# A change to a kernel

A Trainium2 kernel in raw Bass. Each change is traced through the code before it is run; then its result is given, and at the end why.

## The inputs

From the reference program:

~~~python
kernel_name = 'mk_seq_postln_d1_jaxref_r4_970e31'
~~~

The reference program's inputs, by name, type and shape:

~~~text
L0_attn_x: float32 [4, 1024, 256]
L0_attn_Wq: float32 [256, 16, 64]
L0_attn_bq: float32 [16, 64]
L0_attn_Wk: float32 [256, 16, 64]
L0_attn_bk: float32 [16, 64]
L0_attn_Wv: float32 [256, 16, 64]
L0_attn_bv: float32 [16, 64]
L0_attn_Wo: float32 [16, 64, 256]
L0_attn_bo: float32 [256]
L0_ffn_w_ln1: float32 [256]
L0_ffn_w_ln2: float32 [256]
L0_ffn_W_kvd: float32 [256, 64]
L0_ffn_W_qd: float32 [256, 64]
L0_ffn_W_ku: float32 [64, 128]
L0_ffn_W_qu: float32 [64, 128]
L0_ffn_W_vu: float32 [64, 256]
L0_ffn_W_ropeq: float32 [64, 128]
L0_ffn_W_ropek: float32 [256, 128]
L0_ffn_W_o: float32 [256, 256]
L0_ffn_Wg_s: float32 [256, 256]
L0_ffn_Wu_s: float32 [256, 256]
L0_ffn_Wd_s: float32 [256, 256]
L0_ffn_Wg_r: float32 [7, 256, 256]
L0_ffn_Wu_r: float32 [7, 256, 256]
L0_ffn_Wd_r: float32 [7, 256, 256]
L0_ffn_W_router: float32 [256, 7]
L0_ffn_routing_bias: float32 [7]
~~~

## The kernel

This version passes the check below. Parts that the changes do not touch are left out, as marked.

~~~python
from collections import namedtuple
from contextlib import ExitStack
import concourse.bass as bass
import concourse.mybir as mybir
import numpy as np
ALU = mybir.AluOpType
ACT = mybir.ActivationFunctionType
AX = mybir.AxisListType
F32 = mybir.dt.float32
BF16 = mybir.dt.bfloat16
F32R = mybir.dt.float32r
P = 128
U32, I32 = mybir.dt.uint32, mybir.dt.int32
B, S, D = 4, 1024, 256
DC = D // P
ST = S // P
HALF = 512
NH = S // HALF
HEADS, HD = 16, 64
PAIRS = HEADS * HD // P
LN_EPS = 1e-5
Z_EPS = 1e-6
DMA = 16
def linear_attention(nc, x, Wq, bq, Wk, bk, Wv, bv, Wo, bo, x1):
# ... lines 25 to 40 left out
    with ExitStack() as ctx:
# ... lines 42 to 45 left out
        def sem(name):
            return ctx.enter_context(nc.semaphore(name))
# ... lines 48 to 50 left out
        ident = sb("ident1", [P, P])
# ... lines 52 to 91 left out
        const_ready, pick_step = sem("const_ready"), sem("pick_step")
# ... lines 93 to 110 left out
        def _(sp):
# ... lines 112 to 117 left out
            for dst, v, landed in ((bq_c, bq, q_in), (bv_c, bv, o_in)):
                sp.dma_start(dst[:], v.rearrange("(a b) m -> (b m) a", b=2),
                             allow_slow_non_contiguous=True).then_inc(landed, DMA)
# ... lines 121 to 136 left out
        def _(pool):
            pool.memset(ident[:], 0.0).then_inc(const_ready, 1)
# ... lines 139 to 153 left out
            for part in range(2):
                for i in range(2):
                    cols = pick[:, :, :, HD * i:HD * i + HD]
                    pool.wait_ge(pick_step, 6 + 2 * part + i)
# ... lines 158 to 160 left out
            def batch(b, last):
                pool.wait_ge(r_in, b * DMA + DMA)
                pool.tensor_tensor(res[:], res[:], bo_b[:].unsqueeze(1).broadcast_to([P, ST, D]),
                                   ALU.add).then_inc(r_ready, 1)
                pool.wait_ge(mv_ready, b * ST + ST)
                pool.tensor_tensor(ve[:], mv[:, :, 1], eps[:], ALU.add).then_inc(rs_step, 1)
# ... lines 167 to 172 left out
        def _(act):
            act.sem_inc(q_free, 2)
            def k_exp(b):
                for n in range(KN):
                    act.wait_ge(a_used, b * AN + (TK + n + 1))
                    nc.scalar.activation(ke[:, n % 4, :], ku[:, n % 4, :], ACT.Exp, bias=neg1[:]).then_inc(e_ready, 1)
                    if isinstance(b, int) and b == 0 and n == KN // 2:
                        act.wait_ge(q_in, 2 * DMA)
                        nc.scalar.copy(wq_hi[:], wq).then_inc(w_hi_ready, 1)
            act.wait_ge(k_in, 2 * DMA)
            nc.scalar.copy(wk_hi[:], wk).then_inc(w_hi_ready, 1)
# ... lines 184 to 187 left out
            def batch(b, last):
# ... lines 189 to 195 left out
                for s in range(STEPS):
# ... lines 197 to 201 left out
                    if 0 <= s - 2 < PAIRS:
# ... lines 203 to 205 left out
                        nc.scalar.copy(kvT[HD:P, p % 2, HD:P], psV[HD:P, HD:P]).then_inc(kvt_ready, 1)
                act.wait_ge(x_used, b * XN + (XP + X_OF[("kx", PAIRS - 1)] + 1))
                flat = ksb[:].rearrange("p a h -> p (a h)")
                for i in range(2):
                    rows = slice(HD * i, HD * i + HD)
                    for first in (i, HEADS + i):
                        nc.scalar.copy(flat[rows, first:first + 34 * (PAIRS - 1) + 1:34], kx[rows, :, D]).then_inc(ksb_ready, 1)
# ... lines 213 to 218 left out
        def _(dve):
            dve.sem_inc(qe_free, 4)
            def turned_x(b):
                for n in range(TK):
                    dve.wait_ge(a_ready, b * AN + (n + 1))
                    cols, src = slice(n * 256, (n + 1) * 256), psA[n % 2][:].rearrange("p (c t) -> p c t", c=DC)
                    dve.tensor_copy(xT_hi[:, :, cols], src).then_inc(xh_ready, 1)
                    dve.wait_ge(xh_ready, b * TK + (n + 1))
                    dve.tensor_tensor(xT_lo[:, :, cols], src, xT_hi[:, :, cols], ALU.subtract).then_inc(a_used, 1)
            turned_x(0)
            dve.wait_ge(k_in, 2 * DMA)
            dve.tensor_scalar(bk1[:], bk1[:], 1.0, None, ALU.add).then_inc(bias_ready, 1)
            dve.wait_ge(w_hi_ready, 1)
            dve.tensor_tensor(wk_lo[:], wk, wk_hi[:], ALU.subtract).then_inc(w_lo_ready, 1)
            dve.wait_ge(bias_ready, 1)
            def other_weights():
                dve.wait_ge(w_hi_ready, 2)
                dve.tensor_tensor(wq_lo[:], wq, wq_hi[:], ALU.subtract).then_inc(w_lo_ready, 1)
                dve.tensor_scalar(bq1_c[:], bq_c[:], 1.0, None, ALU.add).then_inc(bias_ready, 1)
                dve.wait_ge(o_in, 4 * DMA)
                dve.wait_ge(const_ready, 9)
                for i in range(2):
                    rows = slice(HD * i, HD * i + HD)
                    dve.tensor_copy(bvr[rows, :, HD * i:HD * i + HD],
                                    bv_c[rows, :].unsqueeze(2).broadcast_to([HD, PAIRS, HD])).then_inc(bias_ready, 1)
            def scale_q(b, n):
                half, p = n // PAIRS, n % PAIRS
                cols = qf[:, p, half * HALF:(half + 1) * HALF]
                dve.wait_ge(zb_ready, b * KN + (n + 1))
                dve.tensor_tensor(cols, cols, psQ[n % 2][:], ALU.mult).then_inc(scaled, 1)
            def k_features(b, z_of=None):
# ... lines 250 to 256 left out
                for n in range(KN):
# ... lines 258 to 260 left out
                    cols = slice((n % NH) * HALF, (n % NH + 1) * HALF)
                    dve.tensor_tensor(ku[:, n % 4, :], psA[(TK + n) % 2][:], bk1[:, cols], ALU.add).then_inc(a_used, 1)
# ... lines 263 to 273 left out
            def batch(b, last):
                for n in range(KN):
                    p, half = n // NH, n % NH
# ... lines 277 to 279 left out
                for i, (what, p) in enumerate(ring_x[:2 * PAIRS]):
# ... lines 281 to 283 left out
                    else:
                        dve.scalar_tensor_tensor(mm[:, p, :], bvwo[:, p, :], kx[:, p, D:XW], psX[i % 2][:, 0:D],
                                                 ALU.mult, ALU.add).then_inc(x_used, 1)
# ... lines 287 to 290 left out
                dve.tensor_scalar(den[:], psV[:, 0:HALF // 2], Z_EPS, None, ALU.add).then_inc(z_step, 1)
# ... lines 292 to 296 left out
                dve.scalar_tensor_tensor(zc[:], z_hi[:].bitcast(F32), lo_rows[:], z[:], ALU.mult, ALU.add).then_inc(zc_ready, 1)
# ... lines 298 to 306 left out
                for t in range(ST + 2):
                    if t < ST:
                        i = X_OF[("out", t)]
                        dve.wait_ge(x_ready, b * XN + (XP + i + 1))
                        dve.tensor_tensor(h[:, t, :], psX[i % 2][:, 0:D], res[:, t, :], ALU.add).then_inc(x_used, 1)
# ... lines 312 to 330 left out
        def _(pe):
# ... lines 332 to 348 left out
            def spread_z(b, n):
                half, p = n // PAIRS, n % PAIRS
# ... lines 351 to 358 left out
            def k_product(b, z_of=None):
                for n in range(KN):
                    s, half = n // NH, n % NH
                    pe.wait_ge(a_used, b * AN + max(TK + n - 1, TK if n == 0 else 0))
                    tok, cols = slice(s * P, (s + 1) * P), slice(half * HALF, (half + 1) * HALF)
                    product(psA[(TK + n) % 2][:], lambda c: xT_hi[:, c, tok], lambda c: xT_lo[:, c, tok],
                            lambda c: wk_hi[:, c, cols], lambda c: wk_lo[:, c, cols]).then_inc(a_ready, 1)
# ... lines 366 to 376 left out
            def batch(b, last_batch):
                for n in range(KN):
                    p, half = n // NH, n % NH
# ... lines 380 to 448 left out
QK_ROWS = 96
RMS_EPS = 1e-5
VW = 32
Latent = namedtuple("Latent", "sync gpsimd scalar vector tensor act_rel dve_rel l_ready")
Softmax = namedtuple("Softmax", "sync gpsimd scalar vector tensor load_first prepare")
def latent_projections(nc, x1, w_ln1, W_kvd, W_qd, W_ku, W_qu, W_vu, W_ropeq, W_ropek, rope, qp, kp, v_dram, ctx, ring_ctx, spare):
# ... lines 455 to 460 left out
    def sem(name):
        return ctx.enter_context(nc.semaphore("lp_" + name))
    ident = sb("ident2", [P, P])
# ... lines 464 to 470 left out
    cos, sin = sb("cos", [P, S]), sb("sin", [P, S])
    xin, xn = sb("xin", [P, ST, D]), sb("xn", [P, ST, D])
    ssq, rms, rn = sb("ssq", [P, ST]), sb("rms", [P, ST]), sb("rn", [P, ST])
    inv_d, half, eps = sb("inv_d", [P, ST]), sb("half", [P, ST]), sb("eps2", [P, ST])
    xT = sb("xnT", [P, DC, S])
    lat = sb("lat", [P, S])
    rot = sb("rot", [P, 2, S])
    r1 = spare[:, 0:2].rearrange("p a h t -> p (a h t)").rearrange("p (j s) -> p j s", s=S)
    t1, t2 = (spare[:, 2, 2 * i:2 * i + 2].rearrange("p h t -> p (h t)") for i in range(2))
    part = sb("part", [P, 4, 3, S], BF16)
    vs = sb("vs", [P, NG, ST, GH, VW])
    ring = [ring_ctx.enter_context(nc.psum_tensor(f"lp_ps{i}", [P, S], F32)) for i in range(4)]
# ... lines 483 to 485 left out
    const_ready, w_ready = sem("const2_ready"), sem("w2_ready")
# ... lines 487 to 490 left out
    def sync(sp, early):
# ... lines 492 to 496 left out
        for i, (rows, w) in enumerate(((slice(0, LAT), W_ku), (slice(LAT, P), W_qu), (slice(LAT, P), W_ropeq))):
# ... lines 498 to 500 left out
        for i, table in enumerate((cos, sin)):
            sp.dma_start(table[:], rope[i].unsqueeze(1).broadcast_to([ROPE_W, MH, S])).then_inc(w_in, DMA)
# ... lines 503 to 509 left out
        def batch(b, last):
            def store(j):
                dst = (kp, kp, qp, qp)[j]
                rows = slice(P * (j % 2), P * (j % 2) + P)
                sp.wait_ge(l_ready, b * 4 + (j + 1))
                for i in range(3):
                    sp.dma_start(dst[b, i, rows, :], part[:, j, i, :]).then_inc(part_out[j], DMA)
# ... lines 517 to 522 left out
            store(Q)
            store(QR)
        load_x(1)
        with sp.Fori(0, B - 2) as b:
            batch(b, False)
# ... lines 528 to 536 stand in the diff
    def gpsimd(pool, early):
        pool.memset(w_v[:], 0.0).then_inc(const_ready, 1)
        pool.memset(w_up[:], 0.0).then_inc(const_ready, 1)
        pool.memset(ident[:], 0.0).then_inc(const_ready, 1)
        pool.memset(inv_d[:], 1.0 / D).then_inc(const_ready, 1)
        pool.memset(half[:], 0.5).then_inc(const_ready, 1)
# ... lines 543 to 546 left out
        pool.affine_select(out=ident[:], in_=ident[:], compare_op=ALU.not_equal, fill=1.0, base=0,
                           pattern=[[-1, P]], channel_multiplier=1).then_inc(const_ready, 1)
        def norm(b):
# ... lines 550 to 552 left out
            pool.tensor_tensor(rms[:], rms[:], half[:], ALU.pow).then_inc(rms_step, 1)
            pool.wait_ge(rms_step, b * 3 + 2)
            pool.tensor_tensor(rms[:], rms[:], eps[:], ALU.add).then_inc(rms_step, 1)
        def batch(b, last):
            for j in range(4):
# ... lines 558 to 560 left out
                pool.tensor_tensor(part[:, j, 2, :], r1[:, j, :], part[:, j, 1, :], ALU.subtract).then_inc(l_ready, 1)
        norm(0)
        early(pool)
# ... lines 564 to 566 left out
    def scalar(act):
# ... lines 568 to 571 left out
        def transposed(b):
            for i in range(2):
                act.wait_ge(pe_done, b * PEN + (i + 1))
                nc.scalar.copy(xT[:, :, i * HALF:(i + 1) * HALF],
# ... lines 576 to 579 left out
        def high(b, j, src):
            act.wait_ge(part_out[j], b * PARTS + 1)
            nc.scalar.copy(part[:, j, 0, :], src).then_inc(h_ready, 1)
        def batch(b, last):
            act.wait_ge(pe_done, b * PEN + (PE0 + LATENT + 1))
            nc.scalar.copy(lat[:], ring[3][:]).then_inc(act_rel, 1)
# ... lines 586 to 593 left out
            for i in range(2):
                act.wait_ge(pe_done, b * PEN + (PE0 + VAL0 + i + 1))
                nc.scalar.copy(vs[:, :, 4 * i:4 * i + 4, :, 0:MHD],
# ... lines 597 to 606 left out
    def vector(dve):
# ... lines 608 to 618 left out
        for i, rows in enumerate((slice(0, LAT), slice(LAT, P), slice(LAT, P))):
# ... lines 620 to 622 left out
        def normalise(b):
# ... lines 624 to 626 left out
            if not (isinstance(b, int) and b == 0):
# ... lines 628 to 631 left out
        def rotate(b, i, use):
            src = ring[use % 3]
            dve.wait_ge(pe_done, b * PEN + (PE0 + use + 1))
            dve.tensor_tensor(t1, src[:], cos[:], ALU.mult).then_inc(rope_step, 1)
            dve.tensor_tensor(t2[0:64, :], src[64:P, :], sin[0:64, :], ALU.mult)
            dve.tensor_tensor(t2[64:P, :], src[0:64, :], sin[64:P, :], ALU.mult).then_inc(dve_rel, 1)
            dve.wait_ge(rope_step, b * 2 + (i + 1))
            dve.wait_ge(dve_rel, b * 4 + (2 if i == 0 else 5))
            dve.tensor_tensor(rot[:, i, :], t1, t2, ALU.add).then_inc(rot_ready, 1)
        def split(b, j, src, rel):
            dve.wait_ge(h_ready, b * 4 + (j + 1))
            dve.wait_ge(part_out[j], b * PARTS + 1)
            dve.tensor_tensor(r1[:, j, :], src, part[:, j, 0, :], ALU.subtract).then_inc(rel, 1)
        def middle(b, j):
            dve.tensor_copy(part[:, j, 1, :], r1[:, j, :]).then_inc(m_ready, 1)
# ... lines 647 to 666 left out
    def tensor(pe):
        pe.wait_ge(const_ready, 9)
        def transposes(b, first):
            pe.wait_ge(xn_ready, b * ST + ST)
            for i in range(2):
                if not first:
# ... lines 673 to 676 left out
                for c in range(DC):
                    for s in range(4):
                        at = c * HALF + s * P
                        last = pe.transpose(ring[(TR0 + i) % 3][:, at:at + P], xn[:, 4 * i + s, c * P:(c + 1) * P], ident[:])
# ... lines 681 to 683 left out
        def project(use, pairs):
            for h in range(NH):
                cols = slice(h * HALF, (h + 1) * HALF)
                for i, (w, src) in enumerate(pairs):
                    last = pe.matmul(ring[3 if use == LATENT else use % 3][:, cols], w, src[:, cols], start=i == 0, stop=i == len(pairs) - 1)
# ... lines 689 to 715 left out
def rope_table():
    inv = (1.0 / np.float32(10000.0) ** (np.arange(0, ROPE_W, 2, dtype=np.float32) / np.float32(ROPE_W))).astype(np.float32)
    angle = np.arange(S, dtype=np.float32)[None, :] * np.concatenate([inv, inv])[:, None]
    sign = np.where(np.arange(ROPE_W) < ROPE_W // 2, -1, 1).astype(np.float32)[:, None]
    return np.stack([np.cos(angle), np.sin(angle) * sign]).astype(np.float32)
GH = 4
NG = MH // GH
HI, MID, LO = range(3)
ROWS = QK_ROWS + 3
NEG = -3.0e38
Y_UNITS = [(i, jj, part) for i in range(ST) for part in range(i // 4 + 1) for jj in range(GH // 2)]
Y_STEPS = [(0, i) for i in range(4)] + [(1, i) for i in range(ST)]
def softmax_attention(nc, qp, kp, v_dram, y_dram, slots, ctx, pt, latent):
# ... lines 729 to 734 stand in the diff
        return ctx.enter_context(nc.sbuf_tensor("sm_" + name, shape, dt))
    def sem(name):
        return ctx.enter_context(nc.semaphore("sm_" + name))
    def bank(name, n=None):
        return ctx.enter_context(nc.psum_tensor("sm_" + name, [P, HALF] if n is None else [P, n, HALF], F32))
    qs = [sb(f"qs{i}", [ROWS, GH, S], BF16) for i in range(NG)]
    ks = [sb(f"ks{i}", [ROWS, GH, S], BF16) for i in range(NG)]
    vp = [sb(f"vp{i}", [P, ST, GH * VW]) for i in range(NG)]
    ident = sb("ident3", [P, P], BF16)
    mask = sb("mask", [P, P], BF16)
    mask_t = sb("mask_t", [P, P], BF16)
    zero = sb("zero", [P, GH * ST])
    clear = sb("clear", [P, D])
    ones = sb("ones", [ROWS - QK_ROWS, S], BF16)
    mx = [sb(f"mx{i}", [P, 2, ST, GH]) for i in range(2)]
    neg = [sb(f"neg{i}", [P, GH * ST]) for i in range(2)]
    rem = [sb(f"rem{i}", [P, GH * ST]) for i in range(2)]
    nb = [sb(f"nb{i}", [P, 3, GH * ST], BF16) for i in range(2)]
    mt = [sb(f"mt{i}", [QK_ROWS, P], BF16) for i in range(2)]
    yb = [sb(f"yb{i}", [P, HALF]) for i in range(2)]
    psB = [bank("psS0"), bank("psS1")]
    psA = [bank("psMax0", 2)]
    psB += [bank("psS2")]
    psO = bank("psO")
# ... lines 759 to 765 stand in the diff
    max_ready, max_used = sem("max_ready"), sem("max_used")
    mx_ready, neg_step = sem("mx_ready"), sem("neg_step")
    mt_ready, mt_copied = sem("mt_ready"), sem("mt_copied")
# ... lines 769 to 780 stand in the diff
            f = src[b, part].rearrange("(d h) t -> d h t", h=MH)[:, GH * g:GH * g + GH, :]
            if n == 1:
                return f.rearrange("d h t -> d (h t)")
            if same:
                return f.rearrange("d h t -> d (h t)").unsqueeze(0).broadcast_to([n, MHD, GH * S])
            return src[b, part:part + n].rearrange("c (d h) t -> c d h t", h=MH)[:, :, GH * g:GH * g + GH, :]\
                .rearrange("c d h t -> c d (h t)")
        for dst, src, same in ((qs[g], qp, True), (ks[g], kp, False)):
            for lo, n, part in ((0, 3, HI), (48, 2, MID if same else HI), (80, 1, LO if same else HI)):
                sp.dma_start(dst[lo:lo + 16 * n].rearrange("p h t -> p (h t)"),
                             rows(src, part, n, same)).then_inc(load_in[g], DMA)
        sp.dma_start(vp[g][:], v_dram[b, :, g * ST * GH * VW:(g + 1) * ST * GH * VW].rearrange("t (i c) -> t i c", i=ST)).then_inc(load_in[g], DMA)
    def sync(sp):
# ... lines 794 to 800 stand in the diff
                             src[part * 32:(part + 1) * 32, :]).then_inc(m_in, DMA)
        def store_y(b, g, qh):
            sp.wait_ge(y_copied, at(b, g, 2, qh + 1))
            sp.sem_inc(y_turn, 1)
            sp.dma_start(y_dram[b, qh, g], yb[qh][:]).then_inc(y_out[qh], DMA)
        def group(b, g, last):
            if not (last and g == NG - 1):
                sp.wait_ge(pv_done, at(b, g, SN, 3))
            if not (last and g > 0):
                load(sp, b, g + 3)
# ... lines 811 to 818 left out
        for rows in slots:
            n_rows = rows.shape[0] // P
            sp.dma_start(rows.rearrange("(n p) d -> p n d", p=P),
                         clear[:].unsqueeze(1).broadcast_to([P, n_rows, D])).then_inc(cleared, DMA)
# ... lines 823 to 827 left out
    def prepare(pool):
        pool.memset(clear[:], 0.0).then_inc(clear_ready, 1)
        pool.memset(zero[:], 0.0).then_inc(const_ready, 1)
        pool.memset(ident[:], 0.0).then_inc(const_ready, 1)
        pool.memset(mask[:], 0.0).then_inc(const_ready, 1)
        pool.memset(mask_t[:], 0.0).then_inc(const_ready, 1)
        pool.wait_ge(const_ready, 4)
        pool.affine_select(out=ident[:], in_=ident[:], compare_op=ALU.not_equal, fill=1.0, base=0,
                           pattern=[[-1, P]], channel_multiplier=1).then_inc(const_ready, 1)
        pool.affine_select(out=mask[:], in_=mask[:], compare_op=ALU.is_ge, fill=NEG, base=0,
                           pattern=[[-1, P]], channel_multiplier=1).then_inc(const_ready, 1)
# ... lines 839 to 860 stand in the diff
        for b in range(B - 1):
            for g in range(NG):
                group(b, g, False)
        for g in range(NG):
            group(B - 1, g, True)
    def vector(dve):
        dve.sem_inc(max_used, 2)
        def unit(b, g, u):
# ... lines 869 to 875 stand in the diff
                              AX.X, ALU.max).then_inc(max_used, 1)
            if u == UN - 1:
                dve.wait_ge(max_used, at(b, g, UN, UN + 2))
                dve.tensor_tensor(mx[par][:, 0, 4:ST], mx[par][:, 0, 4:ST], mx[par][:, 1, 4:ST],
                                  ALU.max).then_inc(mx_ready, 1)
# ... lines 881 to 884 left out
        def group(b, g, last):
            for k in range(SN):
                ahead, us = (1, (12 + 2 * k, 13 + 2 * k)) if k < 6 else (2, (2 * k - 12, 2 * k - 11))
                if not (last and g + ahead >= NG):
                    for u in us:
                        unit(b, g + ahead, u)
        for b in range(B - 1):
            for g in range(NG):
                group(b, g, False)
        for g in range(NG):
            group(B - 1, g, True)
    def scalar(act):
        act.wait_ge(latent.l_ready, 4 * B)
# ... lines 898 to 914 stand in the diff
                n = HALF * (qh + 1) - q0
                if k == 9 and not (last and g == NG - 1):
                    copy_maxima(b, g)
                for j in range(GH):
                    act.wait_ge(s_ready, at(b, g, EN, k * GH + j + 1))
                    if j == 0:
                        act.wait_ge(pv_done, at(b, g, SN, k + 1))
                    nc.scalar.activation(pt[:, k % 3, j, 0:n], psB[(k * GH + j) % 3][:, 0:n], ACT.Exp).then_inc(e_ready, 1)
                    if j == 0 and k == 1 and not (first and g == 0):
# ... lines 924 to 928 left out
        for b in range(1, B - 1):
            for g in range(NG):
                group(b, g, False, False)
        for g in range(NG):
            group(B - 1, g, False, True)
# ... lines 934 to 940 stand in the diff
            if u == 0:
                over = g // NG
                pe.wait_ge(load_in[g % NG], (b + over) * LOAD + LOAD)
            diagonal = part == i // 4
            w = P * (i + 1) - HALF * part if diagonal else HALF
# ... lines 946 to 952 stand in the diff
                                 kk[0:QK_ROWS, j, part * HALF:part * HALF + w], start=True, stop=not diagonal)
                if diagonal:
                    last = pe.matmul(psA[u % 2][:, a, w - P:w], ident[:], mask[:], start=False, stop=True)
# ... lines 956 to 964 stand in the diff
                pe.wait_ge(max_used, at(b, NG - 1, UN, UN + 1))
            else:
                pe.wait_ge(max_used, at(b, g + 2, UN, 7))
# ... lines 968 to 973 stand in the diff
                transpose_maxima(0, -1)
            unit(0, 1, u)
        pe.wait_ge(ones_ready, NG * DMA)
        pe.wait_ge(latent.dve_rel, 4 * B + 1)
        def weighted_sum(b, g, k):
# ... lines 979 to 981 left out
            pe.wait_ge(e_ready, at(b, g, EN, (k + 1) * GH + 3))
            if i == 0 and not (isinstance(b, int) and b == 0 and g == 0 and qh == 0):
                pe.wait_ge(y_copied, at(b, g, 2, qh))
            for j in range(GH):
                last = pe.matmul(psO[VW * j:VW * (j + 1), q0 - HALF * qh:HALF], vp[g % NG][:, i, VW * j:VW * (j + 1)],
                                 pt[:, k % 3, j, 0:n], start=i == 0, stop=i == 4 * qh + 3)
            last.then_inc(pv_done, 1)
        def group(b, g, first, last):
# ... lines 990 to 997 stand in the diff
                for j in range(GH):
                    pe.wait_ge(e_ready, at(b, g, EN, k * GH + j + 1))
                    diagonal = i // 4 == qh
                    done = pe.matmul(psB[(k * GH + j) % 3][:, 0:n], ks[g][:, j, i * P:(i + 1) * P], qs[g][:, j, q0:q0 + n],
                                     start=True, stop=not diagonal)
                    if diagonal:
                        done = pe.matmul(psB[(k * GH + j) % 3][:, 0:P], ident[:], mask_t[:], start=False, stop=True)
# ... lines 1005 to 1011 stand in the diff
                if k >= 1:
                    weighted_sum(b, g, k - 1)
                elif not (first and g == 0):
                    weighted_sum(b if g > 0 else b - 1, g - 1 if g > 0 else NG - 1, SN - 1)
# ... lines 1016 to 1023 left out
    return Softmax(sync, gpsimd, scalar, vector, tensor, load_first, prepare)
def latent_and_softmax(nc, x1, w_ln1, W_kvd, W_qd, W_ku, W_qu, W_vu, W_ropeq, W_ropek, rope, qp, kp, v_dram, y_dram, slots):
    with ExitStack() as ctx:
        pt = ctx.enter_context(nc.sbuf_tensor("pt", [P, 3, GH, HALF], F32))
# ... lines 1028 to 1033 left out
        def _(sp):
            latent.sync(sp, softmax.load_first)
# ... lines 1036 to 1053 left out
TT = HALF // P
NCOL = NBLK * TT
# ... lines 1056 to 1060 left out
GROUP_TILES = tuple(TOPK * (hi - lo) + ER - 1 for lo, hi in GROUP_COLS)
GROUP_FIRST = (0, GROUP_TILES[0])
NG2 = len(GROUP_COLS)
NTILE = sum(GROUP_TILES)
# ... lines 1065 to 1068 left out
def routing(nc, ctx, logit, xn_all, sw, idx, tile_e, slots_dram):
    def sb(name, shape, dt=F32):
        return ctx.enter_context(nc.sbuf_tensor("ro_" + name, shape, dt))
    def sem(name):
        return ctx.enter_context(nc.semaphore("ro_" + name))
# ... lines 1074 to 1084 left out
    tri, ones = sb("tri", [P, P], BF16), sb("ones", [P, P], BF16)
    const_ready, p_ready, chain, map_ready, rank_ready, idx_ready = (sem(n) for n in (
        "const_ready", "prob_ready", "step", "map_ready", "rank_ready", "idx_ready"))
# ... lines 1088 to 1094 left out
    def cols(g):
        lo, hi = GROUP_COLS[g]
        return slice(lo, hi), hi - lo
    def wide(v, n):
        return v[:, 0:n].unsqueeze(2).broadcast_to([P, n, ER])
    def constants(pool):
# ... lines 1101 to 1103 left out
        pool.memset(ones[:], 1.0).then_inc(const_ready, 1)
# ... lines 1105 to 1110 left out
    def shares(act, g):
        s, n = cols(g)
# ... lines 1113 to 1122 left out
    def top_first(dve, g):
        s, n = cols(g)
# ... lines 1125 to 1128 left out
        then(dve, dve.scalar_tensor_tensor(prob[:, 0:n, :], hot1[:, 0:n, :], -2.0, prob[:, 0:n, :], ALU.mult, ALU.add))
    def top_second(dve, g):
        s, n = cols(g)
        best(dve, n, top2, hot2)
    def counts(dve, g):
        s, n = cols(g)
        then(dve, dve.tensor_tensor(both[:, 0:n, :], hot1[:, 0:n, :], hot2[:, 0:n, :], ALU.add))
        then(dve, dve.tensor_reduce(n_tiles[:], both[:, 0:n, :].rearrange("p s e -> p e s"), AX.X, ALU.add))
# ... lines 1137 to 1174 left out
        n, at = GROUP_TILES[g], GROUP_FIRST[g]
# ... lines 1176 to 1188 left out
def output_and_router(nc, y_dram, x1, W_o, w_ln2, W_router, routing_bias,
                      Wg_s, Wu_s, Wd_s, Wg_r, Wu_r, Wd_r, wgu_hi, wgu_lo, wd, xn_all, acc, logit, route):
    with ExitStack() as ctx:
# ... lines 1192 to 1195 left out
        def sem(name):
            return ctx.enter_context(nc.semaphore("rt_" + name))
        ident = sb("ident4", [P, P])
# ... lines 1199 to 1203 left out
        half, inv_d, eps = sb("half4", [P, TT]), sb("inv_d4", [P, TT]), sb("eps4", [P, TT])
# ... lines 1205 to 1215 left out
        const_ready = sem("const4_ready")
# ... lines 1217 to 1258 left out
        def _(pool):
            pool.memset(ident[:], 0.0).then_inc(const_ready, 1)
            pool.memset(half[:], 0.5).then_inc(const_ready, 1)
# ... lines 1262 to 1267 left out
            def split(e):
# ... lines 1269 to 1274 left out
                pool.tensor_tensor(wgu_lo[:, e].rearrange("p c j n -> p j c n"), w_raw[:, i, 0:2],
                                   wgu_hi[:, e].rearrange("p c j n -> p j c n"), ALU.subtract).then_inc(w_lo_ready, 1)
                pool.tensor_tensor(wd[:, e, :, 1, :], w_raw[:, i, 2], wd[:, e, :, 0, :], ALU.subtract).then_inc(w_lo_ready, 1)
            pool.wait_ge(w_in, 4 * DMA)
            for t in range(NBLK):
# ... lines 1280 to 1282 left out
                pool.tensor_tensor(rms[:], rms[:], half[:], ALU.pow).then_inc(rms_step, 1)
                pool.wait_ge(rms_step, t * 3 + 2)
                pool.tensor_tensor(rms[:], rms[:], eps[:], ALU.add).then_inc(rms_step, 1)
                split(t)
        @block.scalar
        def _(act):
            def first(t, seen):
                for i in range(2):
                    act.wait_ge(t_ready, seen + (i + 1))
                    nc.scalar.copy(ynT[:, :, i * 256:(i + 1) * 256], psT[i][:].rearrange("p (c n) -> p c n", c=DC)).then_inc(t_used, 1)
# ... lines 1293 to 1296 left out
            def second(t, seen):
                if t >= 1:
                    act.wait_ge(l_ready, t)
                for i in range(2):
                    act.wait_ge(t_ready, seen + (i + 1))
                    nc.scalar.copy(xnT[:, :, i * 256:(i + 1) * 256], psT[i][:].rearrange("p (c n) -> p c n", c=DC)).then_inc(t_used, 1)
            def high(e):
                i = e % 2
                act.wait_ge(raw_in[i], (e // 2 + 1) * 3 * DMA)
                nc.scalar.copy(wd[:, e, :, 0, :], w_raw[:, i, 2]).then_inc(w_hi_ready, 1)
                act.wait_ge(raw_scaled, DC * (e + 1))
                nc.scalar.copy(wgu_hi[:, e].rearrange("p c j n -> p j c n"), w_raw[:, i, 0:2]).then_inc(w_hi_ready, 1)
# ... lines 1309 to 1319 left out
        def _(dve):
# ... lines 1321 to 1324 left out
            def first(t):
                for s in range(TT):
                    src = psY[s % 2][:].rearrange("p (h m) -> p h m", m=VW)
                    dve.wait_ge(y_ready, t * TT + (s + 1))
                    dve.reciprocal(rden[:, s, :], src[:, :, MHD]).then_inc(den_ready, 1)
                    dve.wait_ge(den_ready, t * TT + (s + 1))
                    dve.tensor_tensor(yn[:, s, :].rearrange("p (h m) -> p h m", m=MHD), src[:, :, 0:MHD],
                                      rden[:, s, :].unsqueeze(2).broadcast_to([P, MH, MHD]), ALU.mult).then_inc(y_used, 1)
            def second(t):
                dve.wait_ge(x1_in[t % 2], (t // 2 + 1) * DMA)
                for s in range(TT):
                    dve.wait_ge(o_ready, t * 2 + (s // 2 + 1))
                    dve.tensor_tensor(x2s[:, s, :], psW[s // 2][:, (s % 2) * D:(s % 2 + 1) * D], acc[:, t * TT + s, :],
                                      ALU.add).then_inc(x2_ready, 1)
            def sum_x(t):
                dve.wait_ge(x2_ready, t * TT + TT)
                dve.tensor_tensor(acc[:, t * TT:(t + 1) * TT, :], x2s[:], acc[:, t * TT:(t + 1) * TT, :], ALU.add).then_inc(sum_ready, 1)
# ... lines 1342 to 1347 left out
            def logits(t):
                dve.wait_ge(l_ready, t + 1)
                dve.tensor_tensor(logit[:, t * TT:(t + 1) * TT, :], psL[:, 0:8 * TT].rearrange("p (s e) -> p s e", e=8)[:, :, 0:ER],
                                  rb[:].unsqueeze(1).broadcast_to([P, TT, ER]), ALU.add).then_inc(l_used, 1)
# ... lines 1352 to 1428 left out
XRING, YRING, GRING = 4, 3, 16
STORE_LAG = 4
def experts(nc, slots, y_slots, wgu_hi, wgu_lo, wd, xn_all, acc, sw, idx, tile_e, route, out):
# ... lines 1432 to 1438 left out
    with ExitStack() as ctx:
# ... lines 1440 to 1443 left out
        def sem(name):
            return ctx.enter_context(nc.semaphore("ex_" + name))
        ident = sb("ident", [P, P])
# ... lines 1447 to 1455 left out
        ve, rstd, nm, nb = (sb(n, [P, NCOL]) for n in ("ve", "rstd", "neg_mean", "bias"))
        zero = sb("zero", [P, TT])
# ... lines 1458 to 1465 left out
        const_ready = sem("const_ready")
# ... lines 1467 to 1481 left out
        def _(sp):
            def load(j):
                g = group_of(j)
                if j == GROUP_FIRST[g]:
                    lo, hi = GROUP_COLS[g]
                    sp.wait_ge(scattered[g], TOPK * (hi - lo) * DMA)
                if j >= XRING:
                    sp.wait_ge(x_turned, EARLY + j - XRING + 1)
                sp.dma_start(xg[:, j % XRING, :], slots[g][(j - GROUP_FIRST[g]) * P:(j - GROUP_FIRST[g] + 1) * P, :]).then_inc(x_in[j % XRING], DMA)
# ... lines 1491 to 1506 left out
        def _(pool):
            pool.memset(ident[:], 0.0).then_inc(const_ready, 1)
            pool.memset(eps[:], LN_EPS).then_inc(const_ready, 1)
            pool.memset(mhalf[:], -0.5).then_inc(const_ready, 1)
            pool.memset(zero[:], 0.0).then_inc(const_ready, 1)
# ... lines 1512 to 1516 left out
            def gather(t):
                g = max(g for g in range(NG2) if t * TT >= GROUP_COLS[g][0])
                if t * TT == GROUP_COLS[g][0]:
                    done = GROUP_FIRST[g] + GROUP_TILES[g]
                    for i in range(YRING):
                        pool.wait_ge(y_out[i], len(range(i, done, YRING)) * DMA)
# ... lines 1523 to 1529 left out
            def rsqrt(t):
                pool.wait_ge(mv_ready, t * TT + TT)
                cols = slice(t * TT, (t + 1) * TT)
                pool.tensor_tensor(ve[:, cols], mv[:, cols, 1], eps[:], ALU.add).then_inc(rs_step, 1)
                pool.wait_ge(rs_step, t + 1)
                pool.tensor_tensor(rstd[:, cols], ve[:, cols], mhalf[:], ALU.pow).then_inc(rs_step2, 1)
                pool.tensor_tensor(nm[:, cols], zero[:], mv[:, cols, 0], ALU.subtract).then_inc(rs_step2, 1)
                pool.wait_ge(rs_step2, 2 * t + 2)
                pool.tensor_tensor(nb[:, cols], nm[:, cols], rstd[:, cols], ALU.mult).then_inc(rs_ready, 1)
# ... lines 1539 to 1544 left out
        def _(act):
# ... lines 1546 to 1551 left out
            def x_high(n):
# ... lines 1553 to 1555 left out
                nc.scalar.copy(xT_hi[:, n % 2].rearrange("p c t -> p (c t)"), psX[n % 2][:, 0:D]).then_inc(x_hi_ready, 1)
# ... lines 1557 to 1561 left out
            def h_high(n):
# ... lines 1563 to 1565 left out
                nc.scalar.copy(hT_hi[:, n % 2].rearrange("p c t -> p (c t)"), psH[n % 2][:, 0:D]).then_inc(h_hi_ready, 1)
            def down_low(n):
# ... lines 1568 to 1570 left out
                nc.scalar.copy(dl[:, n % 2, :], psD[:, D:HALF]).then_inc(dl_ready, 1)
# ... lines 1572 to 1588 left out
        def _(dve):
            def x_low(n):
# ... lines 1591 to 1593 left out
                dve.tensor_tensor(xT_lo[:, n % 2].rearrange("p c t -> p (c t)"), psX[n % 2][:, 0:D],
                                  xT_hi[:, n % 2].rearrange("p c t -> p (c t)"), ALU.subtract).then_inc(x_lo_ready, 1)
# ... lines 1596 to 1600 left out
            def h_low(n):
# ... lines 1602 to 1604 left out
                dve.tensor_tensor(hT_lo[:, n % 2].rearrange("p c t -> p (c t)"), psH[n % 2][:, 0:D],
                                  hT_hi[:, n % 2].rearrange("p c t -> p (c t)"), ALU.subtract).then_inc(h_lo_ready, 1)
            def shared_low(n, s):
                dve.wait_ge(d_ready, n + 1)
                dve.tensor_tensor(acc[:, s, :], psD[:, D:HALF], acc[:, s, :], ALU.add).then_inc(acc_half, 1)
# ... lines 1610 to 1675 left out
        def _(pe):
            pe.wait_ge(const_ready, 5)
            picked = {}
            def turn_x(n):
                if n >= 2:
                    pe.wait_ge(x_lo_ready, n - 1)
                if col_of(n) is not None:
                    src = xn_all[:, col_of(n), :]
                else:
                    j = n - EARLY
                    pe.wait_ge(x_in[j % XRING], (j // XRING + 1) * DMA)
                    src = xg[:, j % XRING, :]
# ... lines 1688 to 1785 left out
~~~

## The check

Each version is built for the chip and then run in the instruction-level simulator with its race detector on. The run must end, and the outputs must be finite and agree with the reference within bounds. A version can fail by a data race, a semaphore race, a deadlock, NaN or inf, wrong values, a read of memory that it has not written, or a refusal by the build. The simulator fills memory that was never written with NaN and refuses most reads of bytes that still belong to an earlier tile. The race detector takes semaphore waits and drains, with what follows from them, as order. Queue order serves between TensorE's matmuls and transposes, except in the row-tile case below; on another engine it does not order a compute instruction's write after an earlier compute instruction's read, whatever the distance. It also counts as data races, when nothing orders them, two engines on one PSUM bank and 32-partition quadrant, reads included; two matmuls from different row tiles of one tiling mode into one bank and quadrant; and two Pool instructions in which different Q7 cores both read or both write the same 16 partitions, the cores being counted from each operand's start partition. A wait on an engine's compute instruction covers its earlier compute instructions. Most reads of SBUF or PSUM bytes last written under another tensor's name are refused, padding included.

## Change 1, to the kernel above

~~~diff
--- before.py
+++ after.py
@@ -528,9 +528,11 @@
         for j in range(4):
             sp.wait_ge(part_out[j], PARTS + 1)
         sp.wait_ge(v_out, DMA + 1)
+        early(sp, 0)
         batch(B - 2, True)
-        early(sp)
+        early(sp, 1)
         batch(B - 1, True)
+        early(sp, 2)
         for j in range(4):
             sp.wait_ge(part_out[j], B * PARTS + 1)
         sp.wait_ge(v_out, B * DMA + 1)
@@ -729,6 +731,8 @@
     UN, SN = len(Y_UNITS), len(Y_STEPS)
     EN = SN * GH
     LOAD = 7 * DMA
+    FIRST_UNITS = sum(1 for i, jj, part in Y_UNITS if i < ST // 2)
+    MCOLS = GH * ST // 2
     def at(b, g, per, n):
         return b * (NG * per) + (g * per + n)
     def sb(name, shape, dt=F32):
@@ -759,7 +763,7 @@
     psA += [bank("psMax1", 2)]
     psM = psA[0]
     load_in = [sem(f"load_in{i}") for i in range(NG)]
-    m_in = sem("m_in")
+    m_in, m_half_in = sem("m_in"), sem("m_half_in")
     clear_ready, cleared = sem("clear_ready"), sem("cleared")
     y_out = [sem(f"y_out{i}") for i in range(2)]
     const_ready, ones_ready = sem("const3_ready"), sem("ones_ready")
@@ -769,12 +773,12 @@
     s_ready, e_ready = sem("s_ready"), sem("exp_ready")
     y_turn = sem("y_turn")
     pv_done, y_copied = sem("pv_done"), sem("y_copied")
-    def load_first(sp):
-        sp.wait_ge(const_ready, 8)
-        for i in range(NG):
-            sp.dma_start(ks[i][QK_ROWS:ROWS], ones[:].unsqueeze(1).broadcast_to([ROWS - QK_ROWS, GH, S])).then_inc(ones_ready, DMA)
-        for g in range(3):
-            load(sp, 0, g)
+    def load_first(sp, g):
+        load(sp, 0, g)
+        if g == 1:
+            sp.wait_ge(const_ready, 10)
+            for i in range(NG):
+                sp.dma_start(ks[i][QK_ROWS:ROWS], ones[:].unsqueeze(1).broadcast_to([ROWS - QK_ROWS, GH, S])).then_inc(ones_ready, DMA)
     def load(sp, b, g):
         b, g = (b, g) if g < NG else (b + 1, g - NG)
         def rows(src, part, n, same):
@@ -794,7 +798,7 @@
         for i in range(2):
             sp.sem_inc(y_out[i], 1)
         def store_maxima(b, g):
-            sp.wait_ge(mt_copied, at(b, g, 1, 2))
+            sp.wait_ge(mt_copied, at(b, g, 1, 3))
             dst, src = qs[(g + 1) % NG], mt[(g + 1) % 2]
             for part in range(3):
                 sp.dma_start(dst[QK_ROWS + part:QK_ROWS + part + 1].rearrange("p h (i t) -> p (h i) t", t=P),
@@ -839,22 +843,33 @@
         pool.affine_select(out=mask_t[:], in_=mask_t[:], compare_op=ALU.is_ge, fill=NEG, base=0,
                            pattern=[[1, P]], channel_multiplier=-1).then_inc(const_ready, 1)
         pool.memset(ones[:], 1.0).then_inc(const_ready, 1)
+        for i in range(2):
+            pool.memset(nb[i][:], 0.0).then_inc(const_ready, 1)
     def gpsimd(pool):
         def negate(b, g, par):
             def done(n):
-                return at(b, g, 5, n)
+                return at(b, g, 5, 5 + n)
             pool.wait_ge(mx_ready, at(b, g, 1, 1))
-            pool.tensor_tensor(neg[par][:].rearrange("p (j i) -> p j i", j=GH), zero[:].rearrange("p (j i) -> p j i", j=GH),
-                               mx[par][:, 0].rearrange("p i j -> p j i"), ALU.subtract).then_inc(neg_step, 1)
-            pool.wait_ge(neg_step, done(1))
-            pool.tensor_tensor(nb[par][:, HI], neg[par][:], zero[:], ALU.add).then_inc(neg_step, 1)
-            pool.wait_ge(neg_step, done(2))
-            pool.tensor_tensor(rem[par][:], neg[par][:], nb[par][:, HI], ALU.subtract).then_inc(neg_step, 1)
-            pool.wait_ge(neg_step, done(3))
-            pool.tensor_tensor(nb[par][:, MID], rem[par][:], zero[:], ALU.add).then_inc(neg_step, 1)
-            pool.wait_ge(neg_step, done(4))
-            pool.tensor_tensor(nb[par][:, LO], rem[par][:], nb[par][:, MID], ALU.subtract).then_inc(neg_step, 1)
-        negate(0, 0, 0)
+            out = [nb[par][:, c].rearrange("p (j i) -> p j i", j=GH) for c in range(3)]
+            parts(par, slice(0, GH * ST), slice(0, ST), out, neg_step, done)
+        def parts(par, cols, tiles, out, step, done):
+            def by_head(t):
+                return t[:, cols].rearrange("p (j i) -> p j i", j=GH)
+            minus, rest, none = by_head(neg[par]), by_head(rem[par]), by_head(zero)
+            pool.tensor_tensor(minus, none, mx[par][:, 0, tiles].rearrange("p i j -> p j i"), ALU.subtract).then_inc(step, 1)
+            pool.wait_ge(step, done(1))
+            pool.tensor_tensor(out[HI], minus, none, ALU.add).then_inc(step, 1)
+            pool.wait_ge(step, done(2))
+            pool.tensor_tensor(rest, minus, out[HI], ALU.subtract).then_inc(step, 1)
+            pool.wait_ge(step, done(3))
+            pool.tensor_tensor(out[MID], rest, none, ALU.add).then_inc(step, 1)
+            pool.wait_ge(step, done(4))
+            pool.tensor_tensor(out[LO], rest, out[MID], ALU.subtract).then_inc(step, 1)
+        first_parts = nb[0][:].rearrange("p c n -> p (c n)").rearrange("p (x j c i) -> p x c j i", x=2, j=GH, c=3)
+        pool.wait_ge(max_used, FIRST_UNITS + 2)
+        parts(0, slice(0, MCOLS), slice(0, ST // 2), [first_parts[:, 0, c] for c in range(3)], neg_step, lambda n: n)
+        pool.wait_ge(mx_ready, 1)
+        parts(0, slice(MCOLS, GH * ST), slice(ST // 2, ST), [first_parts[:, 1, c] for c in range(3)], neg_step, lambda n: 5 + n)
         def group(b, g, last):
             if not (last and g == NG - 1):
                 negate(b, g + 1, (g + 1) % 2)
@@ -869,7 +884,7 @@
             g, par = g, g % 2
             i, jj, part = Y_UNITS[u]
             if u == 0 and not (isinstance(b, int) and b == 0 and g < 2):
-                dve.wait_ge(neg_step, at(b, g - 2, 5, 1))
+                dve.wait_ge(neg_step, at(b, g - 2, 5, 6))
             w = P * (i + 1) - HALF * part if part == i // 4 else HALF
             dve.wait_ge(max_ready, at(b, g, UN, u + 1))
             dve.tensor_reduce(mx[par][:, part, i, 2 * jj:2 * jj + 2], psA[u % 2][:, :, 0:w],
@@ -898,17 +913,24 @@
         act.sem_inc(e_ready, 3)
         def copy_maxima(b, g):
             par = (g + 1) % 2
-            act.wait_ge(mt_ready, at(b, g, 1, 2))
+            act.wait_ge(mt_ready, at(b, g, 1, 3))
             nc.scalar.copy(mt[par][:], psM[0:QK_ROWS, 0, 0:P]).then_inc(mt_copied, 1)
         def copy_y(b, g, qh):
             act.wait_ge(pv_done, at(b, g, SN, (SN if qh else 4) + 3))
             act.wait_ge(y_out[qh], at(b, g, DMA, 1))
             nc.scalar.copy(yb[qh][:], psO[:]).then_inc(y_copied, 1)
+        def send_first(half, src, landed):
+            tiles = slice(half * HALF, half * HALF + HALF)
+            for j in range(GH):
+                at = (half * GH + j) * 12
+                act.dma_start(qs[0][QK_ROWS:ROWS, j, tiles], src[at:at + 12, :]).then_inc(landed, DMA)
+        act.wait_ge(mt_ready, 1)
+        nc.scalar.copy(mt[1][:], psM[0:QK_ROWS, 0, 0:P]).then_inc(mt_copied, 1)
+        act.wait_ge(mt_copied, 1)
+        send_first(0, mt[1], m_half_in)
         copy_maxima(0, -1)
-        act.wait_ge(mt_copied, 1)
-        for part in range(3):
-            act.dma_start(qs[0][QK_ROWS + part:QK_ROWS + part + 1].rearrange("p h (i t) -> p (h i) t", t=P),
-                          mt[0][part * 32:(part + 1) * 32, :]).then_inc(m_in, DMA)
+        act.wait_ge(mt_copied, 2)
+        send_first(1, mt[0], m_in)
         def group(b, g, first, last):
             for k, (qh, i) in enumerate(Y_STEPS):
                 q0 = max(HALF * qh, P * i)
@@ -934,7 +956,7 @@
         copy_y(B - 1, NG - 1, 1)
     def tensor(pe):
         pe.sem_inc(pv_done, 3)
-        pe.wait_ge(const_ready, 7)
+        pe.wait_ge(const_ready, 10)
         pe.wait_ge(latent.act_rel, 5 * B)
         def unit(b, g, u):
             i, jj, part = Y_UNITS[u]
@@ -946,7 +968,9 @@
             q, kk = qs[g % NG], ks[g % NG]
             pe.wait_ge(max_used, at(b, g, UN, u + 1))
             if u == (4 if b == 0 and g == 1 else 6) and not (b == 0 and g == 0):
-                pe.wait_ge(mt_copied, at(b, g - 2, 1, 2))
+                pe.wait_ge(mt_copied, at(b, g - 2, 1, 3))
+            if u == FIRST_UNITS + 4 and b == 0 and g == 0:
+                pe.wait_ge(mt_copied, 1)
             for a in range(2):
                 j = 2 * jj + a
                 last = pe.matmul(psA[u % 2][:, a, 0:w], q[0:QK_ROWS, j, i * P:(i + 1) * P],
@@ -956,9 +980,8 @@
             last.then_inc(max_ready, 1)
         def transpose_maxima(b, g, last=False):
             par = (g + 1) % 2
-            pe.wait_ge(neg_step, at(b, g, 5, 10))
-            if not (isinstance(b, int) and b == 0 and g == -1):
-                pe.wait_ge(mt_copied, at(b, g, 1, 1))
+            pe.wait_ge(neg_step, at(b, g, 5, 15))
+            pe.wait_ge(mt_copied, at(b, g, 1, 2))
             if g < 0:
                 pe.wait_ge(max_used, at(b, 1, UN, 5))
             elif last and g + 2 >= NG:
@@ -968,6 +991,11 @@
             pe.matmul(psM[0:QK_ROWS, 0, 0:P], nb[par][:].rearrange("p c n -> p (c n)"), ident[:],
                       start=True, stop=True).then_inc(mt_ready, 1)
         for u in range(UN):
+            if u == FIRST_UNITS + 4:
+                pe.wait_ge(neg_step, 5)
+                pe.wait_ge(max_used, FIRST_UNITS + 5)
+                pe.matmul(psM[0:QK_ROWS, 0, 0:P], nb[0][:].rearrange("p c n -> p (c n)"), ident[:],
+                          start=True, stop=True).then_inc(mt_ready, 1)
             unit(0, 0, u)
         for u in range(8):
             if u == 4:
@@ -990,8 +1018,10 @@
             for k, (qh, i) in enumerate(Y_STEPS):
                 q0 = max(HALF * qh, P * i)
                 n = HALF * (qh + 1) - q0
-                if k == 0:
-                    pe.wait_ge(m_in, at(b, g, 3 * DMA, 3 * DMA))
+                if first and g == 0 and k == 0:
+                    pe.wait_ge(m_half_in, GH * DMA)
+                if k == (4 if first and g == 0 else 0):
+                    pe.wait_ge(m_in, at(b, g, 3 * DMA, GH * DMA))
                 ahead, us = (1, (12 + 2 * k, 13 + 2 * k)) if k < 6 else (2, (2 * k - 12, 2 * k - 11))
                 if first and g == 0 and k < 4:
                     us = range(8 + 3 * k, 11 + 3 * k)
@@ -1005,7 +1035,7 @@
                     done.then_inc(s_ready, 1)
                     if len(us) == 3 and j >= 1:
                         unit(b, g + ahead, us[j - 1])
-                    elif len(us) == 2 and j % 2 == 1 and not (last and g + ahead >= NG):
+                    elif len(us) == 2 and j % 2 == 0 and not (last and g + ahead >= NG):
                         unit(b, g + ahead, us[j // 2])
                 if k == 9 - 1 and not (last and g == NG - 1):
                     transpose_maxima(b, g, last)
~~~

### Trace

1. Hunks in order, using the constants implied by the printed shapes (ST=8, GH=4, NG=4).
   - Latent sync: `early` is called three times, with g=0, 1 and 2, around batches B-2 and B-1.
   - Constants: FIRST_UNITS, MCOLS=16.
   - New semaphore `m_half_in`.
   - `load_first(sp, g)`: one load per call; the `ones` DMAs come at g==1, with const_ready at 10.
   - `store_maxima` waits mt_copied one higher.
   - `prepare` memsets nb[0] and nb[1].
   - Pool: `parts` splits the first group's negation in two, using nb[0] in a new column order; the neg_step base moves by 5.
   - DVE: the neg_step wait is 6 instead of 1.
   - ACT: an extra copy into mt[1], and `send_first` as four DMAs per half.
   - PE: const_ready 10, an extra matmul into psM at u==12, shifted mt_copied and neg_step counts, split m_in waits, and units issued after j=0,2 instead of j=1,3.

2. Early loads. `early(sp, 0)` reads batch 0 of qp, kp and v_dram. It stands after `sp.wait_ge(part_out[j], PARTS + 1)` for every j and `sp.wait_ge(v_out, DMA + 1)`. Could batch 1's stores meet the part_out wait instead of batch 0's? Batch 1's l_ready follows `act.wait_ge(part_out[j], b * PARTS + 1)`, so batch 0 had already landed before batch 1's stores were issued. Calls 1 and 2 come later. The destinations qs, ks and vp have their own names in SBUF. The issued loads are still groups 0, 1 and 2, once each. This closes.

3. const_ready. The memsets of zero, ident, mask and mask_t give 4, three affine_selects give 7, `ones` gives 8 and the two nb memsets give 10. Both PE and the `ones` DMAs wait for 10. `early(pool)` stands in the latent gpsimd code straight after `norm(0)`, so SP waits for nothing that depends on batch B-2. No cycle.

4. Units. Tiles i=0..3 have one part and two jj each, so FIRST_UNITS=8. Tiles 4..7 have four units each, so UN=24. max_used starts at 2. Pool's `wait_ge(max_used, 10)` means units 0..7 are reduced, so mx[0][:,0,0:4] is written. DVE goes on writing tiles 4 and up, which are other bytes. The second half waits mx_ready 1, the first group's merged maxima. This closes.

5. Shapes in `parts`. cols 0:16 with j=4 gives [P,4,4]; mx[:,0,0:4] as "p i j -> p j i" gives [P,4,4]; first_parts[:,0,c] is [P,j,i] = [P,4,4]. The second half has the same shapes at cols 16:32 and tiles 4:8. For other groups cols 0:32 give [P,4,8], and out is nb[:,c] viewed as [P,4,8], the old layout. Every operand is in SBUF, legal for Pool. The chain waits for steps 1..4, then 6..9. Each later step reads only what a waited step wrote.

6. neg_step. The two first halves give 1..10. For (0,1), done(n)=5+5+n=10+n, so it continues at 11. For (1,0) it is 25+n, and (0,3) ended at 25. DVE before rewriting mx[0] at (0,2) waits at(0,0,5,6)=6, the second half's read of mx. For (0,3) it waits 11, negate(0,1)'s first. For (1,0) it waits 20-10+6=16, the first of (0,2). All agree.

7. Extra PE matmul at u==12. It waits neg_step 5 and max_used 13, which is 2+11, so units 0..10 are reduced. Unit 10 was the last in psA[0], which is psM; unit 11 sits in psA[1]. Columns 48..95 of nb[0] hold the memset zeros, ordered by const_ready 10. Could Pool write the x=1 half while PE reads it? Pool waits mx_ready 1, hence DVE unit 23, hence PE unit 23. The Trainium skill (TensorE page) states that matmuls complete in program order, so the extra matmul has finished by then.

8. Is psM overwritten before ACT copies it? In unit(0,0,12), `pe.wait_ge(mt_copied, 1)` stands before the matmuls. ACT reaches `act.wait_ge(mt_ready, 1)` after latent work only, as far as the printed lines show. This also puts waits between the K=128 matmul and the K=96 ones in that bank. No bank collision and no cycle.

9. mt counts. mt_ready and mt_copied go 1 (extra), 2 (g=-1), 3 (g=0).
   - transpose_maxima(0,-1): neg_step at(0,-1,5,15)=10, mt_copied 1.
   - Copy for g=-1: mt_ready 2.
   - Unit (0,1,4): mt_copied at(0,-1,1,3)=2.
   - transpose (0,0): neg_step 15 and mt_copied 2; store_maxima(0,0): mt_copied 3.
   - Middle, g=2: neg_step 25, the end of negate(0,3). Correct.
   - Last transpose (3,2): at = 60+10+15 = 85; negate(3,3) ends at 60+15+5+5 = 85.

10. Row order in the first transfer. nb[0] column = ((x*4+j)*3+c)*4+i, so this is the transposed row. `at = (half*GH+j)*12` takes 12 rows in (c,i) order, each of 128 tokens. The destination is qs[0][96:99, j, half*512:+512], partition c, columns (i t). The flattened orders agree, 1536 elements on both sides. The local name `at` hides the function only inside send_first, which does not call it.

11. Is a [3,512] destination against a [12,128] source refused? Printed loads already pair [48,4096] with [3,16,4096], though there the last dimension agrees. The DMA page of the Trainium skill lets each side have its own pattern: k divides both slowest dimensions (here 3), the semaphore still reaches 16, and measured cases had the two sides' dimensions split differently. Both sides step partitions in dim 0 only, and dtypes agree. No printed rule refuses it, but some doubt about the builder remains.

12. Landing waits. m_half_in gets 4*16=64, and PE waits 64 before k=0. Steps k=0..3 have qh=0 and read columns below 512. m_in gets 64, waited at k==4, where qh=1 begins. For g=1 the wait is 48+64=112, the four first DMAs plus three of store_maxima(0,0). That store waits mt_copied 3, which follows PE's k=8 transpose and so the k=4 wait, meaning increments do not mix.

13. Reuse of mt. mt[1] is rewritten by copy_maxima(0,0), after mt_ready 3, after PE's m_half_in wait. mt[0] is rewritten for g=1, after PE's m_in wait. send_first reads only after ACT's waits on mt_copied 1 and 2. Ordered. Rows 96..98 are disjoint from the load's 0..95 and from the units' q[0:96] reads.

14. Moved units. j=0 gives us[0] and j=2 gives us[1], so the order and number are unchanged. Unit (g+2,6) at k=9 now comes after score j=0 and waits mt_copied g+3. ACT makes that copy at the start of its k=9, needing only the k=8 transpose and k=8 scores, all issued. Unit 0 at k=6 needs load_in, whose load was released by an earlier pv_done, or in the first group was issued by `early(sp, 2)`. Units 4 and 5 still precede the k=8 transpose, whose wait at(b,g+2,24,7) covers unit 4. No cycle.

15. Sync lines 811 to 818 and DVE lines 881 to 884 are left out. Semaphore growth is one, and SBUF does not grow.

16. No fault was found. The riskiest new access is the matmul reading nb[0] and writing psM in the middle of the first group's units. Its waits `neg_step, 5` and `max_used, FIRST_UNITS + 5`, with `pe.wait_ge(mt_copied, 1)` after it, close it. The remaining doubt is the [3,512] against [12,128] DMA at build. The forecast is a pass.

Verdict before the run: it passes the check (chance of passing: 86 in 100).

### Result

The version passed the check. It also gave the right result on a Trainium2 chip.

## Why change 1 passed

A near version failed with a semaphore race:

~~~text
SemaphoreRace: PE (I-6580) waits for semaphore $166 sm_m_in >= 64, which can be met by Activation (I-3462) (incremented it to 16), Activation (I-3463) (incremented it to 32), Activation (I-3464) (incremented it to 48), Activation (I-3465) (incremented it to 64) and also by Activation (I-3469) (incremented it to 80), Activation (I-3470) (incremented it to 96), Activation (I-3471) (incremented it to 112), Activation (I-3472) (incremented it to 128): on hardware the wait may pass after either.
~~~

From that version to this one (the hunks that bear on the fault; 5 others are left out):

~~~diff
--- before.py
+++ after.py
@@ -764,5 +764,5 @@
     psM = psA[0]
     load_in = [sem(f"load_in{i}") for i in range(NG)]
-    m_in, half_step = sem("m_in"), sem("half_step")
+    m_in, m_half_in = sem("m_in"), sem("m_half_in")
     clear_ready, cleared = sem("clear_ready"), sem("cleared")
     y_out = [sem(f"y_out{i}") for i in range(2)]
@@ -920,16 +920,16 @@
             act.wait_ge(y_out[qh], at(b, g, DMA, 1))
             nc.scalar.copy(yb[qh][:], psO[:]).then_inc(y_copied, 1)
-        def send_first(half, src):
+        def send_first(half, src, landed):
             tiles = slice(half * HALF, half * HALF + HALF)
             for j in range(GH):
                 at = (half * GH + j) * 12
-                act.dma_start(qs[0][QK_ROWS:ROWS, j, tiles], src[at:at + 12, :]).then_inc(m_in, DMA)
+                act.dma_start(qs[0][QK_ROWS:ROWS, j, tiles], src[at:at + 12, :]).then_inc(landed, DMA)
         act.wait_ge(mt_ready, 1)
         nc.scalar.copy(mt[1][:], psM[0:QK_ROWS, 0, 0:P]).then_inc(mt_copied, 1)
         act.wait_ge(mt_copied, 1)
-        send_first(0, mt[1])
+        send_first(0, mt[1], m_half_in)
         copy_maxima(0, -1)
         act.wait_ge(mt_copied, 2)
-        send_first(1, mt[0])
+        send_first(1, mt[0], m_in)
         def group(b, g, first, last):
             for k, (qh, i) in enumerate(Y_STEPS):
@@ -1020,7 +1020,7 @@
                 n = HALF * (qh + 1) - q0
                 if first and g == 0 and k == 0:
-                    pe.wait_ge(m_in, GH * DMA)
+                    pe.wait_ge(m_half_in, GH * DMA)
                 if k == (4 if first and g == 0 else 0):
-                    pe.wait_ge(m_in, at(b, g, 3 * DMA, 2 * GH * DMA))
+                    pe.wait_ge(m_in, at(b, g, 3 * DMA, GH * DMA))
                 ahead, us = (1, (12 + 2 * k, 13 + 2 * k)) if k < 6 else (2, (2 * k - 12, 2 * k - 11))
                 if first and g == 0 and k < 4:
~~~

The easiest place to break is the pair of first transfers into `qs[0]`. ACT issues `send_first(0, mt[1], m_half_in)` and later `send_first(1, mt[0], m_in)`. Between them it waits only on `mt_ready` and `mt_copied`, never on the first four DMAs landing, so all eight can be in flight together.

In the near version both halves incremented `m_in`. PE's `pe.wait_ge(m_in, GH * DMA)` before k=0 needs 64. The message names the first four DMAs (16 to 64) and the second four (80 to 128) as able to meet it. The rule is the message's own, and the Trainium skill's DMA page says the same: two DMAs in flight that share a semaphore can pass a wait before the earlier one has landed. PE could then have multiplied with rows 96 to 98 not yet in place.

Here `m_half_in` receives only the first four increments, and PE waits for 64 there before k=0. The second half alone brings `m_in` to 64, awaited at k=4, where columns from 512 on of rows 96 to 98 are first read. The next `m_in` increments come from `store_maxima(0, 0)`. It waits for `mt_copied` 3, which follows the k=8 transpose and so the k=4 wait. The g=1 wait of 112 is therefore 64 + 48.

The trace in hindsight. Step 12 decided it: separate counts of 64, then 112, which recount correctly. Step 16 ranked the early matmul as riskiest; the near run points to the transfers instead.

Step 3, "SP waits for nothing that depends on batch B-2", is false: `early(sp, 1)` follows `batch(B - 2, True)`, whose stores wait on `l_ready`. Only the `const_ready` wait is free of that batch. That `early(pool)` runs `prepare` rests on left-out lines.

Step 11, "measured cases had the two sides' dimensions split differently", is no support here. The result settles that doubt, since the [3,512] against [12,128] DMAs were built and gave right values, on the chip too.

To carry over. To carry over, when one transfer is split into halves that the consumer awaits separately, check whether both can be in flight at once; if so, either give each half its own semaphore and recount the later waits on the old one, or make the issuing engine wait for the first half to land before it issues the second.
